# Feed-forward stage: the rounded high half of the hidden activations moves from VectorE to ScalarE, and the mask-count reductions join the VectorE chain

A Trainium2 kernel in raw Bass, reviewed for correctness before it was run.

## The reference

~~~python
import numpy as np
import jax
import jax.numpy as jnp
def _softmax(x, axis=-1):
    return jax.nn.softmax(x, axis=axis)
def _gelu(x):
    return jax.nn.gelu(x, approximate=True)
def _silu(x):
    return jax.nn.silu(x)
def _sigmoid(x):
    return jax.nn.sigmoid(x)
def _layernorm(x, axis=-1, eps=1e-05):
    m = jnp.mean(x, axis=axis, keepdims=True)
    v = jnp.var(x, axis=axis, keepdims=True)
    return (x - m) / jnp.sqrt(v + eps)
def _scatter_add(tgt, idx, src, axis=0):
    return tgt.at[idx].add(src)
def _segment_sum(src, seg, n):
    return jax.ops.segment_sum(src, seg, n)
kernel_name = 'mk_adaln_attn_ffn_d1_seqx_r4_e086ae'
def setup_inputs(seed: int=0):
    np.random.seed(seed)
    _w = jnp.asarray
    def _rec_inputs():
        import jax
        import jax.numpy as jnp
        _rk = jax.random.key(seed)
        x = -0.0002928 + 1 * jax.random.normal(jax.random.fold_in(_rk, 1), (2, 1024, 256), jnp.float32)
        _lenS = 1024 - jax.random.randint(jax.random.fold_in(_rk, 7), (2,), 0, max(1, 1024 // 4) + 1, jnp.int32)
        _lenS2 = 1024 - jax.random.randint(jax.random.fold_in(_rk, 8), (2,), 0, max(1, 1024 // 4) + 1, jnp.int32)
        cond_256 = -0.106481 + 1.03144 * jax.random.normal(jax.random.fold_in(_rk, 11), (2, 64), jnp.float32)
        _validS = jnp.arange(1024)[None, :] < _lenS[:, None]
        _validS2 = jnp.arange(1024)[None, :] < _lenS2[:, None]
        _causal = jnp.tril(jnp.ones((1024, 1024), dtype=bool))
        mask_SxS_bk1 = jnp.broadcast_to(_validS[0:1, :], (1024, 1024))
        return (x, cond_256, mask_SxS_bk1)
    x, cond_256, mask_SxS_bk1 = _rec_inputs()
    def _L0_cond_setup():
        import jax, jax.numpy as jnp
        import numpy as np
        TOP_K = 2
        EPS = 1e-06
        B, S, H, G, E, M = (2, 512, 256, 64, 8, 512)
        key = jax.random.key(seed)
        ks = jax.random.split(key, 16)
        s_h = 1.0 / np.sqrt(H)
        s_g = 1.0 / np.sqrt(G)
        s_m = 1.0 / np.sqrt(M)
        return {'x': jax.random.normal(ks[0], (B, S, H), jnp.float32), 'genre_embed': jax.random.normal(ks[1], (B, 1, G), jnp.float32), 'rms_w': jnp.ones((H,), jnp.float32), 'wg_W': jax.random.normal(ks[2], (H, E), jnp.float32) * s_h, 'wg_b': jnp.zeros((E,), jnp.float32), 'gg_W': jax.random.normal(ks[3], (G, E), jnp.float32) * s_g, 'gg_b': jnp.zeros((E,), jnp.float32), 'W1': jax.random.normal(ks[4], (E, H, M), jnp.float32) * s_h, 'b1': jnp.zeros((E, M), jnp.float32), 'W2': jax.random.normal(ks[5], (E, M, M), jnp.float32) * s_m, 'b2': jnp.zeros((E, M), jnp.float32), 'W3': jax.random.normal(ks[6], (E, M, H), jnp.float32) * s_m, 'b3': jnp.zeros((E, H), jnp.float32)}
    _L0_cond_all = _L0_cond_setup()
    _L0_cond_in = {k: v for k, v in _L0_cond_all.items() if k in ('rms_w', 'wg_W', 'wg_b', 'gg_W', 'gg_b', 'W1', 'b1', 'W2', 'b2', 'W3', 'b3')}
    del _L0_cond_all
    def _L0_attn_setup():
        import jax, jax.numpy as jnp
        import numpy as np
        D_MODEL = 256
        D_FF = 1024
        FFN_H = int(2 * D_FF / 3)
        B, S = (4, 1024)
        LN_EPS = 1e-05
        ATTN_EPS = 1e-06
        def layer_norm(x, g, b):
            mu = jnp.mean(x, axis=-1, keepdims=True)
            var = jnp.mean(jnp.square(x - mu), axis=-1, keepdims=True)
            return (x - mu) * jax.lax.rsqrt(var + LN_EPS) * g + b
        key = jax.random.key(seed)
        ks = jax.random.split(key, 16)
        s = 0.02
        return {'x': jax.random.normal(ks[0], (B, S, D_MODEL), dtype=jnp.float32), 'Wqkv': jax.random.normal(ks[1], (D_MODEL, 3 * D_MODEL), dtype=jnp.float32) * s, 'bqkv': jnp.zeros((3 * D_MODEL,), jnp.float32), 'Wg': jax.random.normal(ks[2], (D_MODEL, FFN_H), dtype=jnp.float32) * s, 'bg': jnp.zeros((FFN_H,), jnp.float32), 'Wu': jax.random.normal(ks[3], (D_MODEL, FFN_H), dtype=jnp.float32) * s, 'bu': jnp.zeros((FFN_H,), jnp.float32), 'Wd': jax.random.normal(ks[4], (FFN_H, D_MODEL), dtype=jnp.float32) * s, 'bd': jnp.zeros((D_MODEL,), jnp.float32), 'g1': jnp.ones((D_MODEL,), jnp.float32), 'b1': jnp.zeros((D_MODEL,), jnp.float32), 'g2': jnp.ones((D_MODEL,), jnp.float32), 'b2': jnp.zeros((D_MODEL,), jnp.float32)}
    _L0_attn_all = _L0_attn_setup()
    _L0_attn_in = {k: v for k, v in _L0_attn_all.items() if k in ('Wqkv', 'bqkv', 'Wg', 'bg', 'Wu', 'bu', 'Wd', 'bd', 'g1', 'b1', 'g2', 'b2')}
    del _L0_attn_all
    def _L0_cond2_setup():
        import jax, jax.numpy as jnp
        import numpy as np
        EPS = 1e-06
        key = jax.random.key(seed)
        ks = jax.random.split(key, 8)
        B, S, E, C = (2, 512, 256, 64)
        x = jax.random.normal(ks[0], (B, S, E), dtype=jnp.float32)
        mask = jnp.triu(jnp.ones((S, S), dtype=bool), k=1)
        conditioning = jax.random.normal(ks[1], (B, C), dtype=jnp.float32)
        sc = 1.0 / np.sqrt(E)
        Wq = jax.random.normal(ks[2], (E, E), dtype=jnp.float32) * sc
        Wk = jax.random.normal(ks[3], (E, E), dtype=jnp.float32) * sc
        Wv = jax.random.normal(ks[4], (E, E), dtype=jnp.float32) * sc
        Wo = jax.random.normal(ks[5], (E, E), dtype=jnp.float32) * sc
        rms_scale = jnp.ones((E,), dtype=jnp.float32)
        Wc = jax.random.normal(ks[6], (2 * E, C), dtype=jnp.float32) * 0.02
        bc = jax.random.normal(ks[7], (2 * E,), dtype=jnp.float32) * 0.02
        return {'x': x, 'mask': mask, 'conditioning': conditioning, 'Wq': Wq, 'Wk': Wk, 'Wv': Wv, 'Wo': Wo, 'rms_scale': rms_scale, 'Wc': Wc, 'bc': bc}
    _L0_cond2_all = _L0_cond2_setup()
    _L0_cond2_in = {k: v for k, v in _L0_cond2_all.items() if k in ('Wq', 'Wk', 'Wv', 'Wo', 'rms_scale', 'Wc', 'bc')}
    del _L0_cond2_all
    def _L0_ffn_setup():
        import jax, jax.numpy as jnp
        import numpy as np
        B, L, D = (4, 256, 256)
        E, H, K = (16, 128, 8)
        EPS = 1e-12
        def _l2norm(v, axis=-1):
            n = jnp.sqrt(jnp.sum(v * v, axis=axis, keepdims=True))
            return v / jnp.maximum(n, EPS)
        if __name__ == '__main__':
            out = reference(**setup_inputs())
            print(out.shape)
        key = jax.random.key(seed)
        ks = jax.random.split(key, 8)
        s = lambda fan_in: 1.0 / np.sqrt(fan_in)
        return {'x': jax.random.normal(ks[0], (B, L, D), jnp.float32), 'gate_w': jax.random.normal(ks[1], (E, D), jnp.float32) * s(D), 'w_gate': jax.random.normal(ks[2], (E, D, H), jnp.float32) * s(D), 'w_up': jax.random.normal(ks[3], (E, D, H), jnp.float32) * s(D), 'w_down': jax.random.normal(ks[4], (E, H, D), jnp.float32) * s(H), 'sw_gate': jax.random.normal(ks[5], (D, H), jnp.float32) * s(D), 'sw_up': jax.random.normal(ks[6], (D, H), jnp.float32) * s(D), 'sw_down': jax.random.normal(ks[7], (H, D), jnp.float32) * s(H)}
    _L0_ffn_all = _L0_ffn_setup()
    _L0_ffn_in = {k: v for k, v in _L0_ffn_all.items() if k in ('gate_w', 'w_gate', 'w_up', 'w_down', 'sw_gate', 'sw_up', 'sw_down')}
    del _L0_ffn_all
    return {'x': x, 'cond_256': cond_256, 'mask_SxS_bk1': mask_SxS_bk1, 'L0_cond_rms_w': _L0_cond_in['rms_w'], 'L0_cond_wg_W': _L0_cond_in['wg_W'], 'L0_cond_wg_b': _L0_cond_in['wg_b'], 'L0_cond_gg_W': _L0_cond_in['gg_W'], 'L0_cond_gg_b': _L0_cond_in['gg_b'], 'L0_cond_W1': _L0_cond_in['W1'], 'L0_cond_b1': _L0_cond_in['b1'], 'L0_cond_W2': _L0_cond_in['W2'], 'L0_cond_b2': _L0_cond_in['b2'], 'L0_cond_W3': _L0_cond_in['W3'], 'L0_cond_b3': _L0_cond_in['b3'], 'L0_attn_Wqkv': _L0_attn_in['Wqkv'], 'L0_attn_bqkv': _L0_attn_in['bqkv'], 'L0_attn_Wg': _L0_attn_in['Wg'], 'L0_attn_bg': _L0_attn_in['bg'], 'L0_attn_Wu': _L0_attn_in['Wu'], 'L0_attn_bu': _L0_attn_in['bu'], 'L0_attn_Wd': _L0_attn_in['Wd'], 'L0_attn_bd': _L0_attn_in['bd'], 'L0_attn_g1': _L0_attn_in['g1'], 'L0_attn_b1': _L0_attn_in['b1'], 'L0_attn_g2': _L0_attn_in['g2'], 'L0_attn_b2': _L0_attn_in['b2'], 'L0_cond2_Wq': _L0_cond2_in['Wq'], 'L0_cond2_Wk': _L0_cond2_in['Wk'], 'L0_cond2_Wv': _L0_cond2_in['Wv'], 'L0_cond2_Wo': _L0_cond2_in['Wo'], 'L0_cond2_rms_scale': _L0_cond2_in['rms_scale'], 'L0_cond2_Wc': _L0_cond2_in['Wc'], 'L0_cond2_bc': _L0_cond2_in['bc'], 'L0_ffn_gate_w': _L0_ffn_in['gate_w'], 'L0_ffn_w_gate': _L0_ffn_in['w_gate'], 'L0_ffn_w_up': _L0_ffn_in['w_up'], 'L0_ffn_w_down': _L0_ffn_in['w_down'], 'L0_ffn_sw_gate': _L0_ffn_in['sw_gate'], 'L0_ffn_sw_up': _L0_ffn_in['sw_up'], 'L0_ffn_sw_down': _L0_ffn_in['sw_down']}
def reference(x, cond_256, mask_SxS_bk1, L0_cond_rms_w, L0_cond_wg_W, L0_cond_wg_b, L0_cond_gg_W, L0_cond_gg_b, L0_cond_W1, L0_cond_b1, L0_cond_W2, L0_cond_b2, L0_cond_W3, L0_cond_b3, L0_attn_Wqkv, L0_attn_bqkv, L0_attn_Wg, L0_attn_bg, L0_attn_Wu, L0_attn_bu, L0_attn_Wd, L0_attn_bd, L0_attn_g1, L0_attn_b1, L0_attn_g2, L0_attn_b2, L0_cond2_Wq, L0_cond2_Wk, L0_cond2_Wv, L0_cond2_Wo, L0_cond2_rms_scale, L0_cond2_Wc, L0_cond2_bc, L0_ffn_gate_w, L0_ffn_w_gate, L0_ffn_w_up, L0_ffn_w_down, L0_ffn_sw_gate, L0_ffn_sw_up, L0_ffn_sw_down):
    import jax
    import jax.numpy as jnp
    def _L0_cond_ref(x, genre_embed, rms_w, wg_W, wg_b, gg_W, gg_b, W1, b1, W2, b2, W3, b3):
        import jax, jax.numpy as jnp
        import numpy as np
        TOP_K = 2
        EPS = 1e-06
        E = W1.shape[0]
        var = jnp.mean(x * x, axis=-1, keepdims=True)
        xn = rms_w * (x * jax.lax.rsqrt(var + EPS))
        gate = xn @ wg_W + wg_b + (genre_embed @ gg_W + gg_b)
        gate_w = jax.nn.softmax(gate, axis=-1)
        topk_w, topk_i = jax.lax.top_k(gate_w, TOP_K)
        cw = jnp.sum(jax.nn.one_hot(topk_i, E, dtype=x.dtype) * topk_w[..., None], axis=-2)
        h1 = jax.nn.relu(jnp.einsum('bsh,ehm->bsem', x, W1) + b1)
        h2 = jax.nn.relu(jnp.einsum('bsem,emn->bsen', h1, W2) + b2)
        out_e = jnp.einsum('bsen,enh->bseh', h2, W3) + b3
        return jnp.einsum('bseh,bse->bsh', out_e, cw)
    def _L0_attn_ref(x, Wqkv, bqkv, Wg, bg, Wu, bu, Wd, bd, g1, b1, g2, b2):
        import jax, jax.numpy as jnp
        import numpy as np
        D_MODEL = 256
        D_FF = 1024
        FFN_H = int(2 * D_FF / 3)
        B, S = (4, 1024)
        LN_EPS = 1e-05
        ATTN_EPS = 1e-06
        def layer_norm(x, g, b):
            mu = jnp.mean(x, axis=-1, keepdims=True)
            var = jnp.mean(jnp.square(x - mu), axis=-1, keepdims=True)
            return (x - mu) * jax.lax.rsqrt(var + LN_EPS) * g + b
        qkv = jnp.einsum('bsd,de->bse', x, Wqkv) + bqkv
        q, k, v = jnp.split(qkv, 3, axis=-1)
        qp = jax.nn.elu(q) + 1.0
        kp = jax.nn.elu(k) + 1.0
        kv = jnp.einsum('bsd,bse->bde', kp, v)
        num = jnp.einsum('bsd,bde->bse', qp, kv)
        k_sum = jnp.sum(kp, axis=1)
        den = jnp.einsum('bsd,bd->bs', qp, k_sum)[..., None]
        attn = num / (den + ATTN_EPS)
        x = layer_norm(x + attn, g1, b1)
        gate = jnp.einsum('bsd,dh->bsh', x, Wg) + bg
        up = jnp.einsum('bsd,dh->bsh', x, Wu) + bu
        ffn = jnp.einsum('bsh,hd->bsd', jax.nn.silu(gate) * up, Wd) + bd
        return layer_norm(x + ffn, g2, b2)
    def _L0_cond2_ref(x, mask, conditioning, Wq, Wk, Wv, Wo, rms_scale, Wc, bc):
        import jax, jax.numpy as jnp
        import numpy as np
        EPS = 1e-06
        B, S, E = x.shape
        H = 16
        D = E // H
        scale = D ** (-0.5)
        def proj(W):
            return (x @ W.T).reshape(B, S, H, D).transpose(0, 2, 1, 3)
        q, k, v = (proj(Wq), proj(Wk), proj(Wv))
        scores = jnp.einsum('bhsd,bhtd->bhst', q, k) * scale
        scores = jnp.where(mask[None, None, :, :], -jnp.inf, scores)
        attn = jax.nn.softmax(scores, axis=-1)
        out = jnp.einsum('bhst,bhtd->bhsd', attn, v)
        out = out.transpose(0, 2, 1, 3).reshape(B, S, E)
        out = out @ Wo.T
        rms = jnp.sqrt(jnp.mean(out * out, axis=-1, keepdims=True) + EPS)
        xn = out / rms * rms_scale
        mod = jax.nn.silu(conditioning) @ Wc.T + bc
        shift, sc = jnp.split(mod, 2, axis=-1)
        xn = xn * (1.0 + sc[:, None, :]) + shift[:, None, :]
        return xn
    def _L0_ffn_ref(x, gate_w, w_gate, w_up, w_down, sw_gate, sw_up, sw_down):
        import jax, jax.numpy as jnp
        import numpy as np
        B, L, D = (4, 256, 256)
        E, H, K = (16, 128, 8)
        EPS = 1e-12
        def _l2norm(v, axis=-1):
            n = jnp.sqrt(jnp.sum(v * v, axis=axis, keepdims=True))
            return v / jnp.maximum(n, EPS)
        if __name__ == '__main__':
            out = reference(**setup_inputs())
            print(out.shape)
        b, l, d = x.shape
        xf = x.reshape(-1, d)
        logits = _l2norm(xf) @ _l2norm(gate_w).T
        scores = jax.nn.sigmoid(logits)
        topk_scores, topk_idx = jax.lax.top_k(scores, K)
        topk_w = topk_scores / jnp.sum(topk_scores, axis=-1, keepdims=True)
        combine = jnp.sum(jax.nn.one_hot(topk_idx, E, dtype=xf.dtype) * topk_w[..., None], axis=1)
        g = jnp.einsum('nd,edh->neh', xf, w_gate)
        u = jnp.einsum('nd,edh->neh', xf, w_up)
        y = jnp.einsum('neh,ehd->ned', jax.nn.silu(g) * u, w_down)
        routed = jnp.einsum('ned,ne->nd', y, combine)
        shared = jax.nn.silu(xf @ sw_gate) * (xf @ sw_up) @ sw_down
        return (routed + shared).reshape(b, l, d)
    x = x + _L0_attn_ref(_L0_cond_ref(x, cond_256[:, None, :], L0_cond_rms_w, L0_cond_wg_W, L0_cond_wg_b, L0_cond_gg_W, L0_cond_gg_b, L0_cond_W1, L0_cond_b1, L0_cond_W2, L0_cond_b2, L0_cond_W3, L0_cond_b3), L0_attn_Wqkv, L0_attn_bqkv, L0_attn_Wg, L0_attn_bg, L0_attn_Wu, L0_attn_bu, L0_attn_Wd, L0_attn_bd, L0_attn_g1, L0_attn_b1, L0_attn_g2, L0_attn_b2)
    x = x + _L0_ffn_ref(_L0_cond2_ref(x, mask_SxS_bk1, cond_256, L0_cond2_Wq, L0_cond2_Wk, L0_cond2_Wv, L0_cond2_Wo, L0_cond2_rms_scale, L0_cond2_Wc, L0_cond2_bc), L0_ffn_gate_w, L0_ffn_w_gate, L0_ffn_w_up, L0_ffn_w_down, L0_ffn_sw_gate, L0_ffn_sw_up, L0_ffn_sw_down)
    return x
_drawn_inputs = setup_inputs
def setup_inputs(seed=0):
    import zlib
    import numpy as np
    out = dict(_drawn_inputs(seed))
    spreads = {'L0_cond_rms_w': (1.0, 0.2),
     'L0_cond_wg_b': (0.0, 0.1),
     'L0_cond_gg_b': (0.0, 0.1),
     'L0_cond_b1': (0.0, 0.1),
     'L0_cond_b2': (0.0, 0.1),
     'L0_cond_b3': (0.0, 0.1),
     'L0_attn_bqkv': (0.0, 0.1),
     'L0_attn_bg': (0.0, 0.497),
     'L0_attn_bu': (0.0, 0.542),
     'L0_attn_bd': (0.0, 0.1),
     'L0_attn_g1': (1.0, 0.2),
     'L0_attn_b1': (0.0, 0.1),
     'L0_attn_g2': (1.0, 0.2),
     'L0_attn_b2': (0.0, 0.1),
     'L0_cond2_rms_scale': (1.0, 0.2)}
    factors = {}
    for name, (base, spread) in spreads.items():
        noise = np.random.default_rng([zlib.crc32(name.encode()), seed]).standard_normal(out[name].shape)
        drawn = base * np.exp(spread * noise) if base else spread * noise
        out[name] = jnp.asarray(drawn.astype(out[name].dtype))
    for name, factor in factors.items():
        out[name] = (out[name] * factor).astype(out[name].dtype)
    return out
~~~

## The kernel before

This version passed the check below.

Parts that the change does not touch are left out, as marked.

~~~python
import math
from contextlib import ExitStack
import concourse.bass as bass
from concourse import mybir
ALU = mybir.AluOpType
ACT = mybir.ActivationFunctionType
F32 = mybir.dt.float32
F32R = mybir.dt.float32r
BF16 = mybir.dt.bfloat16
I32 = mybir.dt.int32
U32 = mybir.dt.uint32
U8 = mybir.dt.uint8
AX = mybir.AxisListType
P = 128
GT = 512
ET = 256
PASSES = ((0, 0), (0, 1), (1, 0))
MASKED = -1e30
class Chain:
    def __init__(self, eng, sem):
        self.eng, self.sem, self.base, self.k = eng, sem, 0, 0
    def on(self, eng):
# ... lines 23 to 28 left out
def adaln_block(nc, d, out):
    T, D = d["x"].shape
    B = d["cond"].shape[0]
    S = T // B
    C = d["cond"].shape[1]
    NT, KC, G = T // P, D // P, T // GT
    TG = GT // P
    NB = NT // B
    E1, _, M1 = d["W1"].shape
    MC = M1 // P
    F = d["Wg"].shape[1]
    FC = -(-F // P)
    FR = F - (FC - 1) * P
    E2, _, H2 = d["w_gate"].shape
    HD = 16
    NH = D // HD
    HC = NH // KC
    LW = D + 2
    QT = S // P
    KB = 32
    NKB = S // KB
    with ExitStack() as ctx:
        def sem(name):
            return ctx.enter_context(nc.semaphore(name))
        def sb(name, shape, dt=F32):
            return ctx.enter_context(nc.sbuf_tensor(name, shape, dt))
        psum = ctx.enter_context(nc.psum_tensor("psum", [P, 8, GT], F32))
# ... lines 56 to 61 left out
        TILES = 2 * T // ET + E1 - 1
        LONG = (TILES + T // ET + 1) * ET
        y_rows = nc.dram_tensor("y_rows", [2 * T + (TILES + 1) * ET, D], F32, kind="Internal").ap()
# ... lines 65 to 71 left out
        def gate_sem(name):
            gate_sems.append(nc.alloc_semaphore(name=name))
# ... lines 74 to 78 left out
        def stage_experts1(held, la_raw, la_in, la_w, la_split, la_rows, la_rin, spare, la_head):
# ... lines 80 to 94 left out
            NW = O3 + MC * D
            PARTS = ((0, O2, KC), (O2, O3, MC), (O3, NW, MC))
            CHUNKS = ((0, O2, 0), (O2, (O2 + O3) // 2, 1), ((O2 + O3) // 2, O3, 1), (O3, NW, 2))
            NC = len(CHUNKS)
            CH = 2 * MC
            CP = CH // 2
            TT = ET // P
            NBLK = TILES * TT
            NB1 = 2 * TT
            NT2 = 2 * NT
            OFFS = NT2 * 3 // 4
            MARK = 2 * T
            MASK = 4 * T * P - P
            SQV = 2
            RUN = (32, 16, 28, 16, 10)
            assert MARK % T == 0 and MARK // P + NT2 <= 256 and P & (P - 1) == 0
            assert TT * D == GT and 2 * ET == GT and KC * ET == GT
            with ExitStack() as st:
                def sbl(name, shape, dt=F32):
                    return st.enter_context(nc.sbuf_tensor(name, shape, dt))
# ... lines 115 to 145 left out
                W_OFF = NT2 * P
                W_END = W_OFF + NT2 * 3 * (NBLK - NB1)
# ... lines 148 to 152 left out
                SPANS = (slice(0, NB1), slice(NB1, NBLK))
# ... lines 154 to 335 left out
                def _(act):
# ... lines 337 to 342 left out
                    def logits_out(g):
                        act.wait_ge(flat, g + 1)
                        act.activation(lgT[:, g * GT:(g + 1) * GT], ps[(0, 2, 5, 6)[g]][0:E1, :], ACT.Copy).then_inc(flat_out, 1)
                    for i in range(NT - SQV):
                        if i % TG == 0:
# ... lines 348 to 360 left out
                    def weights_hi(par, c, loads):
                        o, o_end, n = CHUNKS[c]
                        act.wait_ge(win[n], 16 * loads)
                        act.activation(half_of(par, 0, c), raw[:, o:o_end], ACT.Copy).then_inc(whi, 1)
                    act.wait_ge(zeroed, 6)
                    for c in range(NC):
# ... lines 367 to 378 left out
                    def rows_hi(n):
                        act.wait_ge(xturned, n + 1)
                        act.activation(xs[0][:, :, :], ps[5][:, :].rearrange("p (k t) -> p k t", k=KC),
                                       ACT.Copy).then_inc(xhi, 1)
                    def step(n, e, first, later):
                        def evacuate(layer):
# ... lines 385 to 670 left out
        def query_high(act, q_hi, u, ready, done, before=0):
            m, g = query_of(u)
            act.wait_ge(ready, before + u + 1)
            act.activation(q_hi[:, m, g * GT:(g + 1) * GT].bitcast(F32R), query_bank(u), ACT.Copy).then_inc(done, 1)
        def query_low(dve, q_hi, q_lo, u, ready, done, before=0):
            m, g = query_of(u)
# ... lines 677 to 679 left out
        def stage_linear_attention(qp, ff_raw, ff_in, ff_w, ff_b, ff_head, la_rin, w, wsp, bkv, gb, second, la_head):
# ... lines 681 to 692 left out
            with ExitStack() as st:
                def sbl(name, shape, dt=F32):
                    return st.enter_context(nc.sbuf_tensor(name, shape, dt))
                bq = sbl("la_bq", [P, KC])
                qe_sb, qr_sb = sbl("la_qesb", [P, 2, GT]), sbl("la_qrsb", [P, 2, GT])
                KS = 3
                k32, ke_sb = sbl("la_k32", [P, KS, D]), sbl("la_kesb", [P, KS, D])
                KT = 3
# ... lines 701 to 708 left out
                NQ = KC * G
                OL = NB // TG
                KLAG = 2
# ... lines 712 to 731 left out
                def _(sp):
# ... lines 733 to 738 left out
                    for v, s_ in zip(ff_b, ("bg", "bu")):
                        sp.dma_start(v[:, 0:FC - 1], d[s_ + "_cols"]).then_inc(ff_bin, 16)
                        sp.dma_start(v[0:FR, FC - 1:FC], d[s_][(FC - 1) * P:F].rearrange("(p a) -> p a", a=1),
                                     allow_slow_non_contiguous=True).then_inc(ff_bin, 16)
# ... lines 743 to 839 left out
                def _(act):
                    def halves(g):
                        act.wait_ge(gathered[g], 16 * 2)
                        for i in range(g * TG, (g + 1) * TG):
                            act.activation(y[:, i, :], y[:, i, :], ACT.Copy, scale=top2[:, i, 0:1]).then_inc(half, 1)
                    def hi(n):
                        k, sl = split_at(n)
                        act.wait_ge(turned, n0 + n + 1)
                        act.activation(act_hi[:, k, sl], turned_bank(n), ACT.Copy).then_inc(hi_done, 1)
                    def query(n):
                        act.wait_ge(qps, n + 1)
# ... lines 851 to 856 left out
                    def query_hi(n):
                        m, sl = split_at(n)
                        act.wait_ge(qsum, n + 1)
                        act.activation(qp[0][:, m, sl], qr_sb[:, n % 2, :], ACT.Copy).then_inc(qhi, 1)
                    def keys(i):
                        act.wait_ge(kt, i + 1)
                        if i >= KT:
                            act.wait_ge(kvps, i - KT + 1)
                        act.activation(kt_s[i % KT][0][:, D:2 * D], ps[3 + i % 2][:, D:2 * D], ACT.Copy).then_inc(vhi, 1)
                        if i >= KS:
                            act.wait_ge(klo, i - KS + 1)
# ... lines 868 to 870 left out
                    def sums_out(b):
                        act.wait_ge(kvps, (b + 1) * NB)
                        for c in range(KC):
                            if b:
                                act.wait_ge(kvdone, (b - 1) * KC + c + 1)
                            act.activation(kv32[:, c, :], ps[5 + c][:, 0:LW], ACT.Copy).then_inc(kvout, 1)
                    halves(0)
                    for k in range(KC):
                        hi(k)
                    for n in range(2):
                        act.wait_ge(ff_in[n], 16)
                        act.activation(ff_w[n][0][:, :, 0:F], ff_raw[n][:, :, :], ACT.Copy).then_inc(ff_hi, 1)
                    act.wait_ge(bq_in, 16)
                    for i in range(NT):
# ... lines 885 to 910 left out
                def _(pool):
# ... lines 912 to 918 left out
                    for n in range(2):
                        pool.memset(ff_b[n][:, FC - 1:FC], 0.0).then_inc(ones, 1)
                    pool.memset(minus[:, :], -1.0).then_inc(ones, 1)
                    for n in range(2):
# ... lines 923 to 1071 left out
        def stage_feed_forward(qp, raw, mask_rows, mask_home, w, b_, ff_head, pj_raw, pj_in, xk, gb, free, wq, qsplit, qps, q_hi, qhi, rawd, at):
# ... lines 1073 to 1084 left out
            with ExitStack() as st:
                def sbl(name, shape, dt=F32):
                    return st.enter_context(nc.sbuf_tensor(name, shape, dt))
                wd = [sbl(f"ff_wd{h}", [P, FC, D], F32R) for h in "hl"]
                sl_sb, h32 = sbl("ff_silusb", [P, 2, GT]), sbl("ff_h32sb", [P, 2, GT])
                HS = KC * T // GT
# ... lines 1091 to 1096 left out
                NS = G * FC
                COUNTED = {g * FC + m: (g - 1) * 4 + n for g in (1, 2) for n, m in enumerate((0, 2, 3, 5))}
                assert len(COUNTED) == QT
                L1 = G - 1
                def low_part(eng, s):
                    eng.wait_ge(hhi, s + 1)
                    eng.tensor_tensor(hh[1][:, s % HS, :], h32[:, s % 2, :], hh[0][:, s % HS, :], ALU.subtract).then_inc(hsp, 1)
                @block.sync
                def _(sp):
                    sp.wait_ge(padded, 1)
                    sp.dma_start(rawd[:, 0:FC - 1, :],
                                 d["Wd"][0:(FC - 1) * P].rearrange("(c p) n -> p c n", p=P)).then_inc(d_in, 16)
                    sp.dma_start(rawd[0:FR, FC - 1, :], d["Wd"][(FC - 1) * P:F]).then_inc(d_in, 16)
                    for n, name in enumerate(("g2", "be2", "bd")):
                        sp.dma_start(gb[:, n, :], d[name].partition_broadcast(P)).then_inc(gin, 16)
# ... lines 1112 to 1115 left out
                    for n, rows_of in enumerate(mask_rows):
                        sp.dma_start(mask_home(n).bitcast(I32),
                                     d["mask"].rearrange("(q p) t -> p q t", p=P)[:, rows_of, :]).then_inc(mask_in[n], 16)
                @block.tensor
                def _(pe):
                    def up(s):
                        if s > 2:
                            pe.wait_ge(h32d, s - 1 if s > 3 else 1)
                        ff_up(pe, w, s, hps)
                    def down(g):
                        if g == 0:
                            pe.wait_ge(wsp, 1)
                        pe.wait_ge(hsp, (g + 1) * FC)
                        for j in range(TG):
                            i = g * TG + j
                            if i >= 2:
                                pe.wait_ge(used, i - 1)
                            for n, (m, (a, b)) in enumerate((m, p) for m in range(FC) for p in PASSES):
                                last = pe.matmul(ps[4 + i % 2][:, 0:D], hh[a][:, (g * FC + m) % HS, j * P:(j + 1) * P],
                                                 wd[b][:, m, :], start=n == 0, stop=n == 3 * FC - 1)
                            last.then_inc(ops, 1)
                            if g == L1 - 1 and j == 0:
                                count_keys()
# ... lines 1139 to 1165 left out
                            last = pe.transpose(ps[6 + k % 2][:, j * P:(j + 1) * P],
                                                y[:, L1 * TG + j, k * P:(k + 1) * P], ident[:, :])
                            if j == TG - 1:
                                last.then_inc(turned, 1)
                    for g in range(G):
                        for m in range(2, FC):
                            up(g * FC + m)
                        if g + 1 < G:
                            for m in range(2):
                                up((g + 1) * FC + m)
                            down(g)
                            if g:
                                turn(g - 1)
                    pe.wait_ge(qsplit, 2)
                    for u in range(KC):
                        pe.wait_ge(h32d, NS - 1 + u)
                        query_product(pe, wq, u, qps)
                    down(L1)
                    for u in range(KC, 2 * KC):
                        query_product(pe, wq, u, qps)
                    pe.wait_ge(lo_done, n0 + L1 * KC)
                    for j in range(TG):
                        turn_last(j)
                @block.scalar
                def _(act):
                    def hi(g):
                        sl = slice(g * GT, (g + 1) * GT)
                        for k in range(KC):
                            act.wait_ge(turned, n0 + g * KC + k + 1)
                            act.activation(act_hi[:, k, sl], ps[6 + k % 2], ACT.Copy).then_inc(hi_done, 1)
                    def take_root(g):
                        sl = slice(g * TG, (g + 1) * TG)
                        act.wait_ge(rreq, g + 1)
                        act.activation(rstd[:, sl], rstd[:, sl], ACT.Sqrt).then_inc(root, 1)
                    act.wait_ge(bin_, 16 * 4)
                    for s in range(NS):
                        g, m = s // FC, s % FC
                        act.wait_ge(hps, 2 * s + 1)
                        if s >= 2:
                            act.wait_ge(h32d, s - 1)
                        act.activation(sl_sb[:, s % 2, :], ff_banks(s)[0], ACT.Silu,
                                       bias=bg[:, m:m + 1]).then_inc(sil, 1)
                        if g and m == 2:
                            take_root(g - 1)
                        if g and m == 3:
                            norm_group(act, y, g - 1, rstd, shift, shifted, scaled)
                        if g >= 2 and m == 1:
                            hi(g - 2)
                        if g == 1 and m == FC - 1:
                            act.wait_ge(pj_in, 48)
                            act.activation(wq[0][:, :, :], pj_raw[:, 0, :, :], ACT.Copy).then_inc(qsplit, 1)
                        if g == L1 and m == 2:
                            act.activation(at.identb[:, :], ident[:, :], ACT.Copy).then_inc(at.ready, 1)
                    for u in range(KC):
                        query_high(act, q_hi, u, qps, qhi)
                    act.wait_ge(hps, 2 * NS)
                    for n, home in enumerate((at.wk, at.wv)):
                        act.activation(home[0], pj_raw[:, n + 1, :, :], ACT.Copy).then_inc(at.weights, 1)
                    for i in range(L1 * TG, NT):
                        if i == NT - 1:
                            query_high(act, q_hi, KC, qps, qhi)
                        act.wait_ge(rreq, L1 + i - L1 * TG + 1)
                        act.activation(rstd[:, i:i + 1], rstd[:, i:i + 1], ACT.Sqrt).then_inc(root, 1)
                        if i == L1 * TG + 1:
                            hi(L1 - 1)
                        if i < NT - 1:
                            act.wait_ge(inverted, i - L1 * TG + 1)
                            act.activation(y[:, i, :], y[:, i, :], ACT.Copy, scale=rstd[:, i:i + 1]).then_inc(spread, 1)
                    act.activation(at.idle[:, :], ident[:, 0:1], ACT.Exp)
                    hi(L1)
                    query_high(act, q_hi, KC + 1, qps, qhi)
                @block.gpsimd
                def _(pool):
                    def constants():
                        pool.memset(at.one[:, :], 1.0).then_inc(at_ones, 1)
                        pool.iota(at.rank[:, :], pattern=[[1, NKB]], base=0, channel_multiplier=0,
                                  allow_small_or_imprecise_dtypes=True).then_inc(at_ones, 1)
                        owns = ((at.own8, HC, HD), (at.own4, HB, KB))
                        for own, heads, size in owns:
                            pool.memset(own[:, :], 1.0).then_inc(at_ones, 1)
                        pool.wait_ge(at_ones, 4)
                        for own, heads, size in owns:
                            pool.affine_select(out=own[:, :], in_=own[:, :], compare_op=ALU.is_ge, fill=0.0,
                                               base=0, pattern=[[-size, heads]], channel_multiplier=1).then_inc(at_ones, 1)
                        pool.wait_ge(at_ones, 6)
# ... lines 1251 to 1255 left out
                        for b in range(B):
                            pool.tensor_tensor(at.vb[:, b, :, :, HD], at.own4[:, :].unsqueeze(1).to_broadcast([P, 4, HB]),
                                               at.one[:, 0:4 * HB].rearrange("p (n h) -> p n h", n=4), ALU.mult).then_inc(at.ready, 1)
                    pool.memset(rawd[:, FC - 1, :], 0.0).then_inc(padded, 1)
                    for s in range(NS):
                        g, m = s // FC, s % FC
                        if s < NS - 2:
                            low_part(pool, s)
                        if g == 2 and m == 0:
                            pool.wait_ge(qsplit, 1)
                            pool.tensor_tensor(wq[1][:, :, :], pj_raw[:, 0, :, :], wq[0][:, :, :], ALU.subtract).then_inc(qsplit, 1)
                        if g == 1 and m == 2:
                            constants()
                        if m % 2 and s < 4 * G:
                            r = s // 2 // 2
                            sl = slice(r * TG, (r + 1) * TG)
                            if s // 2 % 2 == 0:
                                pool.wait_ge(gin, 48)
                                pool.tensor_tensor(y[:, sl, :], y[:, sl, :], group_rows(gb[:, 2, :]), ALU.add).then_inc(biased, 1)
                            else:
                                pool.wait_ge(xin[r], 16)
                                pool.tensor_tensor(xk[:, sl, :], xk[:, sl, :], group_rows(gb[:, 1, :]), ALU.add).then_inc(xbiased, 1)
                    sl = slice((L1 - 1) * TG, L1 * TG)
                    pool.wait_ge(scaled, L1)
                    pool.tensor_tensor(y[:, sl, :], y[:, sl, :], group_rows(gb[:, 0, :]), ALU.mult).then_inc(gained, 1)
                    pool.wait_ge(gained, 1)
                    pool.wait_ge(xbiased, L1)
                    pool.tensor_tensor(y[:, sl, :], y[:, sl, :], xk[:, sl, :], ALU.add).then_inc(joined, 1)
                    for n, home in enumerate((at.wk, at.wv)):
                        pool.wait_ge(at.weights, n + 1)
                        pool.tensor_tensor(home[1], pj_raw[:, n + 1, :, :], home[0], ALU.subtract).then_inc(at.wsp, 1)
                    pool.wait_ge(xbiased, G)
                    for j in range(TG - 1):
                        i = L1 * TG + j
                        pool.wait_ge(spread, j + 1)
                        pool.tensor_tensor(y[:, i, :], y[:, i, :], xk[:, i, :], ALU.add).then_inc(joined, 1)
                @block.vector
                def _(dve):
                    ch = dve_chain.on(dve)
                    def hidden(s):
                        m = s % FC
                        dve.wait_ge(sil, s + 1)
                        dve.wait_ge(hps, 2 * s + 2)
                        if s >= 2:
                            dve.wait_ge(hsp, s if s == NS - 1 else s - 1)
                        dve.scalar_tensor_tensor(out=h32[:, s % 2, :], in0=ff_banks(s)[1],
                                                 scalar=bu[:, m:m + 1], in1=sl_sb[:, s % 2, :],
                                                 op0=ALU.add, op1=ALU.mult).then_inc(h32d, 1)
                        dve.wait_ge(h32d, s + 1)
                        if s >= HS:
                            dve.wait_ge(ops, ((s - HS) // FC + 1) * TG)
                        dve.tensor_copy(hh[0][:, s % HS, :], h32[:, s % 2, :]).then_inc(hhi, 1)
                        if s >= NS - 2:
                            low_part(dve, s)
                    def lo(g):
                        sl = slice(g * GT, (g + 1) * GT)
                        for k in range(KC):
                            dve.wait_ge(hi_done, n0 + g * KC + k + 1)
                            dve.tensor_tensor(act_lo[:, k, sl], ps[6 + k % 2], act_hi[:, k, sl],
                                              ALU.subtract).then_inc(lo_done, 1)
                    def add(g):
                        dve.wait_ge(biased, g + 1)
                        for i in range(g * TG, (g + 1) * TG):
                            dve.wait_ge(ops, i + 1)
                            dve.tensor_tensor(y[:, i, :], ps[4 + i % 2][:, 0:D], y[:, i, :], ALU.add).then_inc(used, 1)
                            if g == L1 - 1 and i % TG < TG - 1:
                                (live_count, live_order, live_list)[i % TG]()
                        for i in range(g * TG, (g + 1) * TG):
                            dve.wait_ge(used, i + 1)
                            last = dve.bn_stats(stats[:, i, :], y[:, i, :])
                        ch.link(last)
                        for i in range(g * TG, (g + 1) * TG):
                            last = dve.bn_aggr(mv[:, i, :], stats[:, i, :])
                        ch.link(last)
                        sl = slice(g * TG, (g + 1) * TG)
                        norm_root(ch, rreq, mv[:, sl, 1], rstd[:, sl], 1e-5)
                    def count(q):
                        n = 0 if q < mask_rows[0].stop else 1
                        dve.wait_ge(mask_in[n], 16)
                        dve.tensor_reduce(free[:, q, :], mask_home(n)[:, q - mask_rows[n].start, :].bitcast(U8)
                                          .rearrange("p (j t) -> p j t", t=KB), AX.X, ALU.add)
                    def norm(g):
                        shift_group(ch, g, mv, rstd, shift, root, shifted)
                    def gain(g):
                        dve.wait_ge(scaled, g + 1)
                        dve.wait_ge(xbiased, g + 1)
                        gain_group(ch, y, g, gb[:, 0, :], xk[:, g * TG:(g + 1) * TG, :]).then_inc(normed, 1)
                    def add_last(j):
                        i = L1 * TG + j
                        dve.wait_ge(ops, i + 1)
                        dve.tensor_tensor(y[:, i, :], ps[4 + i % 2][:, 0:D], y[:, i, :], ALU.add).then_inc(used, 1)
                        dve.wait_ge(used, i + 1)
                        ch.link(dve.bn_stats(stats[:, i, :], y[:, i, :]))
                        ch.link(dve.bn_aggr(mv[:, i, :], stats[:, i, :]))
                        norm_root(ch, rreq, mv[:, i:i + 1, 1], rstd[:, i:i + 1], 1e-5)
                    def norm_last(j):
                        i = L1 * TG + j
                        ch.link(dve.scalar_tensor_tensor(out=y[:, i, :], in0=y[:, i, :], scalar=mv[:, i, 0:1], in1=gb[:, 0, :],
                                                         op0=ALU.subtract, op1=ALU.mult))
                        dve.wait_ge(root, L1 + j + 1)
                        if j < TG - 1:
                            dve.reciprocal(rstd[:, i:i + 1], rstd[:, i:i + 1]).then_inc(inverted, 1)
                            return
                        ch.link(dve.reciprocal(rstd[:, i:i + 1], rstd[:, i:i + 1]))
                        dve.scalar_tensor_tensor(out=y[:, i, :], in0=y[:, i, :], scalar=rstd[:, i:i + 1], in1=xk[:, i, :],
                                                 op0=ALU.mult, op1=ALU.add).then_inc(normed, 1)
                    def free_keys():
                        ch.link(dve.tensor_scalar(free[:, :, :], free[:, :, :], -1.0, float(KB), ALU.mult, ALU.add))
                        dve.tensor_reduce(at.keys[:, :], free[:, :, :].rearrange("p q j -> p j q"), AX.X, ALU.add).then_inc(seen, 1)
                        ch.link(dve.tensor_reduce(at.cnt[:, :], free[:, :, :], AX.X, ALU.add))
                        ch.link(dve.reciprocal(at.pen[:, :], at.cnt[:, :]))
                        dve.tensor_scalar(at.pen[:, :], at.pen[:, :], 0.0, None, ALU.mult).then_inc(at.penned, 1)
                    def live_count():
                        dve.wait_ge(counts_ps, 1)
                        dve.wait_ge(at_ones, 2)
                        dve.tensor_scalar(at.lv[:, :], ps[7][:, 0:NKB], 0.0, None, ALU.is_gt).then_inc(seen, 1)
                        dve.wait_ge(seen, 2)
                        ch.link(dve.tensor_reduce(at.nl[:, :], at.lv[:, :], AX.X, ALU.add))
                        ch.link(dve.tensor_scalar(at.nl[:, :], at.nl[:, :], 1.0, None, ALU.max))
                        ch.link(dve.tensor_copy(at.n_live[:, :], at.nl[:, :]))
                        ch.link(dve.tensor_scalar(at.rb[:, :], at.lv[:, :], 1000.0, -900.0, ALU.mult, ALU.add))
                        ch.link(dve.tensor_tensor(at.rb[:, :], at.rb[:, :], at.rank[:, :], ALU.subtract))
                    def live_order():
# ... lines 1379 to 1388 left out
                    for s in range(NS):
                        g, m = s // FC, s % FC
                        hidden(s)
                        if g == L1 and m == 0:
# ... lines 1393 to 1423 left out
        def stage_attention(q_hi, homes, mask_rows, mask_home, v_tok, wq, qps, qhi, at, load_ahead, pre, loaded, e2_raw, e2_in):
# ... lines 1425 to 1440 left out
            LAG = 2
            SP_ = 2 * G
            HS = 4
            e2_split = sem("e2_split")
            OL = G // B
# ... lines 1446 to 1448 left out
            with ExitStack() as st:
                def sbl(name, shape, dt=F32):
                    return st.enter_context(nc.sbuf_tensor(name, shape, dt))
                NQP = G * KC
                QB = NQP // 2
                SCALE = float(HD) ** -0.5
# ... lines 1455 to 1521 left out
                def _(pe):
# ... lines 1523 to 1574 left out
                    with pe.Fori(0, n_blocks) as j:
# ... lines 1576 to 1596 left out
                        values(j, NI - 1)
                    def turn(g, first_bank, done, free, n):
                        if first_bank == 0:
                            pe.wait_ge(rows_set, n_blocks * NI + g * TG)
                        for k in range(KC):
                            if g:
                                pe.wait_ge(free, n + (g - 1) * KC + k + 1)
                            for j in range(TG):
                                last = pe.transpose(ps[first_bank + k % 2][:, j * P:(j + 1) * P],
                                                    xc[:, g * TG + j, k * P:(k + 1) * P], ident[:, :])
                            last.then_inc(done, 1)
                    def product(g):
                        pe.wait_ge(lo_done, n0 + (g + 1) * KC)
                        for i in tiles_of(g):
                            if i >= 2:
                                pe.wait_ge(copied, i - 1)
                            for n, (k, (a, b)) in enumerate((k, p) for k in range(KC) for p in PASSES):
                                last = pe.matmul(ps[2 + i % 2][:, 0:D], actT[a][:, k, i * P:(i + 1) * P],
                                                 w[b][:, k, :], start=n == 0, stop=n == 3 * KC - 1)
                            last.then_inc(ops, 1)
                            if i % TG == TG // 2 - 1 and g + 1 < G:
                                turn(g + 1, 0, turned, lo_done, n0)
# ... lines 1619 to 1637 left out
                    def up(s, step, e):
# ... lines 1639 to 1641 left out
                        for v, (o, bank) in enumerate(((0, ps[s % 2]), (OU, ps[2 + s % 2]))):
                            pe.wait_ge((esil, h32d)[v], step + 1)
                            for n, (k, (a, b)) in enumerate((k, p) for k in range(KC) for p in PASSES):
                                last = pe.matmul(bank[:, :], e2_w[par][a][:, o + k * H2:o + (k + 1) * H2],
# ... lines 1646 to 1698 left out
                def _(act):
                    act.nop().then_inc(ptc, 2)
                    def block_hi(j):
                        jt = block_at(act, j)
                        act.activation(xt[0], act_hi[:, :, :].rearrange("p k (b s) -> p (k b) s", b=B)
                                       [:, :, bass.ds(jt * KB, KB)].unsqueeze(2).to_broadcast([P, KC * B, 4, KB]), ACT.Copy).then_inc(xhi, 1)
                    def mask_block(j):
                        jt = block_at(act, j)
# ... lines 1707 to 1710 left out
                    def keys_hi(j):
                        act.wait_ge(kps, j + 1)
                        act.activation(kt[0][:, :, :].rearrange("p n t -> p (n t)"), ps[7][:, 0:KC * B * KB], ACT.Copy).then_inc(khi, 1)
                    def exponentials(j, i):
                        act.wait_ge(zed, j * NI + i + 4)
# ... lines 1716 to 1719 left out
                    def weights_out(j, i):
                        act.wait_ge(tps, j * NI + i + 1)
                        if i >= 2:
                            act.wait_ge(pvps, j * NI + i - 1)
                        act.activation(pT[:, i % 2, :], ps[3 + i % 2], ACT.Copy).then_inc(ptc, 1)
                    n = live_blocks(act)
                    with act.Fori(0, n) as j:
# ... lines 1727 to 1741 left out
                    def hi(g, banks, wait, done, n):
                        sl = slice(g * GT, (g + 1) * GT)
                        for k in range(KC):
                            act.wait_ge(wait, n + g * KC + k + 1)
                            act.activation(act_hi[:, k, sl], ps[banks + k % 2], ACT.Copy).then_inc(done, 1)
                    def logits_out(g):
                        act.wait_ge(lflat, g + 1)
                        act.activation(lgT[:, g * GT:(g + 1) * GT], ps[7][0:E2, :], ACT.Copy).then_inc(flat_out, 1)
                    def squares(g, ready, per, sums, done):
                        for i in tiles_of(g):
                            if per and i % TG == TG // 2 and g + 1 < G:
                                hi(g + 1, 0, turned, hi_done, n0)
                            if per and i % 2 == 0:
                                for j in (i, i + 1):
                                    act.wait_ge(ops, j + 1)
                                    act.activation(xc[:, j, :], ps[2 + j % 2][:, 0:D], ACT.Copy).then_inc(copied, 1)
                            act.wait_ge(ready, i + 1 if per else g + 1)
                            if i >= 2:
# ... lines 1760 to 1786 left out
                    def body(s, step, *_):
                        if s is None:
                            return
                        act.wait_ge(hps, 2 * step + 1)
                        act.wait_ge(h32d, step + 1)
                        act.activation(sl_sb[:, s % 2, :], ps[s % 2][:, :], ACT.Silu).then_inc(esil, 1)
                    hidden_steps(act, body)
                @block.gpsimd
                def _(pool):
# ... lines 1796 to 1832 left out
                    def body(s, step, *_):
                        if s is None:
                            return
                        pool.wait_ge(hhi, step + 1)
                        pool.tensor_tensor(hh[1][:, s % HS, :], h32[:, s % 2, :], hh[0][:, s % HS, :],
                                           ALU.subtract).then_inc(hsp, 1)
                    hidden_steps(pool, body)
                @block.vector
                def _(dve):
# ... lines 1842 to 1846 left out
                    def block_lo(j):
                        jt = block_at(dve, j)
                        dve.tensor_copy(xt[1], act_lo[:, :, :].rearrange("p k (b s) -> p (k b) s", b=B)
                                        [:, :, bass.ds(jt * KB, KB)].unsqueeze(2).to_broadcast([P, KC * B, 4, KB])).then_inc(xlo, 1)
                    def keys_lo(j):
                        dve.wait_ge(khi, j + 1)
# ... lines 1853 to 1865 left out
                    def maximum(j, i):
                        dve.wait_ge(sps, j * NI + i + 1)
                        dve.tensor_reduce(mn[:, i, :], ps[i % 3].rearrange("p (h t) -> p h t", t=KB), AX.X, ALU.max).then_inc(red, 1)
                    def new_maximum(j, i):
                        dve.wait_ge(red, j * NI + i + 1)
                        dve.tensor_tensor(mn[:, i, :], mn[:, i, :], mx[:, i, :], ALU.max).then_inc(mnew, 1)
                    def shift(j, i):
# ... lines 1873 to 1875 left out
                        dve.tensor_tensor(z[:, i % 3, :].rearrange("p (h t) -> p h t", t=KB), ps[i % 3].rearrange("p (h t) -> p h t", t=KB),
                                          mn[:, i, :].unsqueeze(2).to_broadcast([P, NH, KB]), ALU.subtract).then_inc(zed, 1)
                    def add(j, i):
                        dve.wait_ge(scaled, j * NI + i + 1)
# ... lines 1880 to 1928 left out
                    def hidden(s, step, later):
# ... lines 1930 to 1933 left out
                        dve.tensor_tensor(h32[:, s % 2, :], ps[2 + s % 2][:, :], sl_sb[:, s % 2, :],
                                          ALU.mult).then_inc(h32d, 1)
                        dve.wait_ge(h32d, step + 3)
                        dve.tensor_copy(hh[0][:, s % HS, :], h32[:, s % 2, :]).then_inc(hhi, 1)
                    dve.nop().then_inc(h32d, 2)
                    dve.nop().then_inc(used, 4)
                    dve.wait_ge(loaded, 16 * 6)
# ... lines 1941 to 2034 left out
        mask_rows = (slice(0, QT // 2 + 1), slice(QT // 2 + 1, QT))
        def mask_home(n):
            words = (mask_rows[n].stop - mask_rows[n].start) * (S // 4)
            return ff_raw[n][:, :, :].rearrange("p k n -> p (k n)")[:, 0:words].rearrange("p (q t) -> p q t", t=S // 4)
# ... lines 2039 to 2047 left out
        HB, NI = NH // 4, B * QT
# ... lines 2049 to 2087 left out
def kernel(**inputs):
# ... lines 2089 to 2119 left out
    d = {k[3:]: nc.dram_tensor(k, v.shape, mb.dt.from_np(v.dtype), kind="ExternalInput").ap()
         for k, v in arrays.items()}
    out = nc.dram_tensor("out", d["x"].shape, mb.dt.float32, kind="ExternalOutput").ap()
# ... lines 2123 to 2126 left out
~~~

## The change

The feed-forward stage splits each hidden tile `h32` into a float32r high part `hh[0]` and a low part `hh[1]`. The high-part copy leaves VectorE, which also carries the products, layer norm and mask counts. ScalarE now makes it right after the SiLU of the same step, waiting on `h32d` for the product and on `ops` for the ring slot. VectorE then no longer waits for its own product each step, so the mask-count reductions are linked into the VectorE chain to keep their order with `free_keys`.

~~~diff
--- before.py
+++ after.py
@@ -1204,8 +1204,12 @@
                         if s >= 2:
                             act.wait_ge(h32d, s - 1)
                         act.activation(sl_sb[:, s % 2, :], ff_banks(s)[0], ACT.Silu,
                                        bias=bg[:, m:m + 1]).then_inc(sil, 1)
+                        act.wait_ge(h32d, s + 1)
+                        if s >= HS:
+                            act.wait_ge(ops, ((s - HS) // FC + 1) * TG)
+                        act.activation(hh[0][:, s % HS, :], h32[:, s % 2, :], ACT.Copy).then_inc(hhi, 1)
                         if g and m == 2:
                             take_root(g - 1)
                         if g and m == 3:
                             norm_group(act, y, g - 1, rstd, shift, shifted, scaled)
@@ -1300,12 +1304,8 @@
                             dve.wait_ge(hsp, s if s == NS - 1 else s - 1)
                         dve.scalar_tensor_tensor(out=h32[:, s % 2, :], in0=ff_banks(s)[1],
                                                  scalar=bu[:, m:m + 1], in1=sl_sb[:, s % 2, :],
                                                  op0=ALU.add, op1=ALU.mult).then_inc(h32d, 1)
-                        dve.wait_ge(h32d, s + 1)
-                        if s >= HS:
-                            dve.wait_ge(ops, ((s - HS) // FC + 1) * TG)
-                        dve.tensor_copy(hh[0][:, s % HS, :], h32[:, s % 2, :]).then_inc(hhi, 1)
                         if s >= NS - 2:
                             low_part(dve, s)
                     def lo(g):
                         sl = slice(g * GT, (g + 1) * GT)
@@ -1331,10 +1331,10 @@
                         norm_root(ch, rreq, mv[:, sl, 1], rstd[:, sl], 1e-5)
                     def count(q):
                         n = 0 if q < mask_rows[0].stop else 1
                         dve.wait_ge(mask_in[n], 16)
-                        dve.tensor_reduce(free[:, q, :], mask_home(n)[:, q - mask_rows[n].start, :].bitcast(U8)
-                                          .rearrange("p (j t) -> p j t", t=KB), AX.X, ALU.add)
+                        ch.link(dve.tensor_reduce(free[:, q, :], mask_home(n)[:, q - mask_rows[n].start, :].bitcast(U8)
+                                                  .rearrange("p (j t) -> p j t", t=KB), AX.X, ALU.add))
                     def norm(g):
                         shift_group(ch, g, mv, rstd, shift, root, shifted)
                     def gain(g):
                         dve.wait_ge(scaled, g + 1)
~~~

## The check

The check is the build for the chip, then a run in the instruction-level simulator with its race detector on. The run must end, and the outputs must be finite and agree with the reference within bounds. The ways it can end:

A. it passes
B. a data race: two accesses to the same memory (SBUF, PSUM or DRAM) that nothing orders, a PSUM bank conflict among them
C. a semaphore race: a wait that different increments can meet, or an increment or clear that is not ordered with a wait and can change what the wait sees
D. deadlock or hang: instructions wait on each other for ever, whether the build finds the cycle, the simulator stops, or the run times out
E. NaN or inf turns up in an output or on the way
F. wrong values: finite, but they differ from the reference by more than the check allows
G. a read of memory that was never written or still holds another tile's data, or an access out of bounds
H. the build refuses the kernel: no space, an operand or instruction that the hardware rules do not allow, or a check of the builder such as low-precision accumulation
I. the chip stops the program with an error

## The review, before the run

Sizes: T=2048, D=256 and F=682 give KC=2, G=4, TG=4, FC=6, NS=24 and HS=8.

**`h32`, two slots.** VectorE writes slot s%2. ScalarE now reads it after `act.wait_ge(h32d, s + 1)`, and GpSimd reads it in `low_part` after `hhi >= s+1`. The rewrite two steps later waits for `hsp >= s-1`. That is `low_part(s-2)`, which itself waited for ScalarE's copy s-2 through `hhi`, so both readers are covered. For s=23 the wait is `hsp >= 23`: 22 GpSimd increments plus VectorE's one, with no spare increment to meet it early. Safe.

**`hh[0]`, eight slots.** Copies 8–13 wait for `ops >= 4`, 14–19 for 8, and 20–23 for 12. Slots 0–5 belong to group 0, the tiles of s=6–11 to group 1, and s=12–15 to group 2, so each wait covers the old reader. `down(g)` waited for `hsp >= 6(g+1)`, so GpSimd's old read of the slot is covered too. PE sees the new data through `hhi`, then `hsp`.

**First use of the `hh` slots and the stage boundary.** Whatever VectorE was ordered behind at the product also holds for ScalarE, because it waits for that product's `h32d`. Later reuse of `h32` storage follows `low_part(23)`, which waits for `hhi >= 24`.

**Semaphores.** `hhi` is now incremented by ScalarE alone, 24 times. `h32d` stays VectorE only and `ops` stays PE only. VectorE loses its own `ops` waits, but its `add` already waits for every tile.

**Cycles.** New edge: ScalarE's extra work after SiLU s now follows product s. Product s needs `sil >= s+1` (already issued), `hps >= 2s+2` and `hsp >= s-1`, none of which needs ScalarE's later work at step s.
- At s=8 ScalarE waits for `ops >= 4`. `down(0)` follows `up(7)` and needs `used` up to 2 from `add(0)`. The old product code also waited for `ops` at s=8, so `add(0)` must already precede it. The same reasoning covers s=14 and s=20.
- At m=1, `hi(g-2)` waits for `turn(g-2)`, behind `down(g-1)` and VectorE's `add(g-1)`. Product s is done by then.
- At m=2 and m=3, `take_root` and `norm_group` follow the copy. A cycle needs VectorE to call `norm` before the m=2 product or `gain` before the m=3 product. Those calls are in omitted lines. The loop starts each trip with `hidden(s)`, and the counts sit at m=0, 2, 3 and 5, which suggests `add` at m=1 and `gain` at m=4.
- At s=11 the `pj_in` wait comes after copy 11, so GpSimd's `qsplit` wait at s=12 is not circular.

**VectorE's own ordering.** The deleted `dve.wait_ge(h32d, s + 1)` also retired all earlier VectorE work each step. The Trainium skill's VectorE page says queue order alone does not make a same-engine read-after-write safe. The unlinked `count` reductions depended on it: count 7 at s=17 was retired at s=18 before `free_keys`. They are now in `ch.link`. Visible `add`, `free_keys`, `live_count`, `add_last` and `norm_last` use links, `used`, `seen` or `root`. `low_part(dve, 22)` waits for `hhi >= 23`, so it sees its product.

**Values and build.** ScalarE already writes other high parts with `ACT.Copy`, such as `act_hi` and `qp[0]`. The low part subtracts the stored high value, so the split stays consistent. The Trainium skill's ScalarE page puts copy in every table set. The copy touches no PSUM, so it adds no bank conflict.

**Least trusted place.** The omitted VectorE trip body could hold another unlinked pair, such as the `wd` split behind `wsp`, that leaned on the deleted wait. It also holds the `norm` and `gain` trip numbers.

Chances: A 81%, B 8%, C 1%, D 6%, E 1%, F 1%, G 1%, H 1%, I 0%.

Forecast: A

## The result

The version passed the check. It also gave the right result on a Trainium2 chip.

## An earlier try

An earlier version of this change failed with a data race:

~~~text
RaceCondition: Single-core race (core 0)
READ(at_free) without proper synchronization with prior op WRITE(at_free) which is DVE instruction #626, but this READ is only synchronized with DVE instructions through #625.
Prior Instruction I-6926 : DVE TensorReduce wait:S[ff_mask1]>=16 out=[dt.float32@at_free_set+224:[[256, 128], [1, 32]]] in=[dt.uint8@ff_raw1_set+2048:[[5456, 128], [32, 32], [1, 32]]] op=AluOpType.add axis=AxisListType.X 
Current Instruction I-6931 : DVE TensorScalarPtr out=[dt.float32@at_free_set:[[256, 128], [1, 256]]] in=[dt.float32@at_free_set:[[256, 128], [1, 256]], -1, 32] op0=AluOpType.mult reverse0=False op1=AluOpType.add reverse1=False apply_transpose=False is_tensor_scalar_addr=False is_scalar_tensor_tensor=False is_tensor_tensor_scan=False negate_second_output=False  update:S[dve_chain]++1
~~~

From that version to this one:

~~~diff
--- before.py
+++ after.py
@@ -1326,20 +1326,20 @@
                         ch.link(last)
                         for i in range(g * TG, (g + 1) * TG):
                             last = dve.bn_aggr(mv[:, i, :], stats[:, i, :])
                         ch.link(last)
                         sl = slice(g * TG, (g + 1) * TG)
                         norm_root(ch, rreq, mv[:, sl, 1], rstd[:, sl], 1e-5)
                     def count(q):
                         n = 0 if q < mask_rows[0].stop else 1
                         dve.wait_ge(mask_in[n], 16)
-                        dve.tensor_reduce(free[:, q, :], mask_home(n)[:, q - mask_rows[n].start, :].bitcast(U8)
-                                          .rearrange("p (j t) -> p j t", t=KB), AX.X, ALU.add)
+                        ch.link(dve.tensor_reduce(free[:, q, :], mask_home(n)[:, q - mask_rows[n].start, :].bitcast(U8)
+                                                  .rearrange("p (j t) -> p j t", t=KB), AX.X, ALU.add))
                     def norm(g):
                         shift_group(ch, g, mv, rstd, shift, root, shifted)
                     def gain(g):
                         dve.wait_ge(scaled, g + 1)
                         dve.wait_ge(xbiased, g + 1)
                         gain_group(ch, y, g, gb[:, 0, :], xk[:, g * TG:(g + 1) * TG, :]).then_inc(normed, 1)
                     def add_last(j):
                         i = L1 * TG + j
                         dve.wait_ge(ops, i + 1)
~~~

## Which parts matter

Each of these was run through the same check:

- the change without its part at lines 1208 to 1208 (from `if g and m == 2:`) of the kernel before: deadlocked ("DeadlockException: Deadlock detected! / simulate(): machine quiescent with 55 timeline(s) still parked — deadlock: /   core 0 I-5825: parked on DeviceAcquire { device: Engine { engine: PE, component: WAIT_STAGE }, role: OTHER, parts: DeviceParts { mask: 65535, mode: 0 } }")
- the change without its part at lines 1304 to 1307 (from `dve.wait_ge(h32d, s + 1)`) of the kernel before: failed with a data race ("RaceCondition: Single-core race (core 0) / WRITE(qp) without proper synchronization with prior op WRITE(qp) which is DVE instruction #564, but this WRITE is only synchronized with DVE instructions through #563. / Prior Instruction I-6771 : DVE TensorCopy wait:S[ff_h32]>=1 out=[dt.float32r@qp_set:[[8192, 128], [1, 512]]] in=[dt.float32@ff_h32sb_set:[[1024, 128], [1, 512]]]  update:S[ff_hhi]++1")
- the change without its part at lines 1335 to 1336 (from `dve.tensor_reduce(free[:, q, :], mask_home(n)[:, q - mask_rows[n].star`) of the kernel before: failed with a data race ("RaceCondition: Single-core race (core 0) / READ(at_free) without proper synchronization with prior op WRITE(at_free) which is DVE instruction #626, but this READ is only synchronized with DVE instructions through #625. / Prior Instruction I-6926 : DVE TensorReduce wait:S[ff_mask1]>=16 out=[dt.float32@at_free_set+224:[[256, 128], [1, 32]]] in=[dt.uint8@ff_raw1_set+2048:[[5456, 128], [32, 32], [1, 32]]] op=AluOpType.add axis=AxisListType.X ")

## Why

The change moves one writer, and each of its three parts is decided by a run.

**The high copy must have one producer, and it must exist.** `hhi` is now incremented only by ScalarE, in `act.activation(hh[0][:, s % HS, :], h32[:, s % 2, :], ACT.Copy).then_inc(hhi, 1)`. Without the four added ScalarE lines the run deadlocked.
- In code order, VectorE's product at s=2 stands behind `hsp >= 1`.
- The first `hsp` increment is GpSimd's `low_part(pool, 0)`, behind `hhi >= 1`, which nothing then raises.
- PE's `up(4)` waits for `h32d >= 3`, and `h32d` stops at 2. The parked instruction in the message is on PE; its trip is not counted out here.

**The old copy had to go.** With both copies present, the detector reported a `WRITE(qp)` against the prior DVE TensorCopy with `wait:S[ff_h32]>=1`. That wait value is the s=0 copy, so `hh[0]` lies in the `qp` storage. The message as printed does not name the second writer's engine. The ScalarE copy at s=0 fits: both would write slot 0 after `h32d >= 1`, with nothing between them.

**The copy reads a finished product.** `act.wait_ge(h32d, s + 1)` orders it behind the product. The rewrite of the same `h32` slot at s+2 waits for `hsp >= s+1`, or for `hsp >= 23` when that rewrite is step 23. Step s's low part must be done by then, and it waited for `hhi >= s+1`, so both readers are covered. Without the `h32d >= s + 1` wait, no visible line would order the read behind product s; not run.

**Slot reuse in `hh[0]`.** `act.wait_ge(ops, ((s - HS) // FC + 1) * TG)` gives 4 for s=8–13, 8 for s=14–19 and 12 for s=20–23, which matches the groups of the old tiles. PE also issues `down(0)`, `down(1)` and `down(2)` before `up(8)`, `up(14)` and `up(20)`, and the SiLU waits on `hps` from those. Whether the `ops` wait is needed at all was not run.

**The deleted wait did a second job.** In the kernel before, `dve.wait_ge(h32d, s + 1)` made VectorE wait for its own product on every step, and so for the reductions queued before it. The earlier try dropped that wait and left `count` unlinked. `free_keys` then failed: its `tensor_scalar` over all of `free` was synchronised only through DVE #625, while #626 was the reduction writing `at_free_set+224`.
- 224 is 7 × 32, so this is `count(7)`, the last mask row. The input offset agrees: (7 − 5) × 1024 bytes = 2048.
- By `COUNTED`, q=7 belongs to s=17.

`ch.link(dve.tensor_reduce(...))` puts that write on the chain that the later reads follow. The run without this part gave the same message.

**What the evidence does not settle.** The message says the failing read was synchronised through DVE #625, and by `COUNTED` the other seven reductions come at earlier steps than `count(7)`, so that read was already ordered behind them. Whether any of the seven needs its link for another reason was not run. The call sites of `norm` and `gain` and the body of `link` are in omitted lines. The pass shows that no cycle stopped the run and that the detector reported no further pair. Nothing shows whether the move saves time.

## On a chip

The kernel gave the right result on a Trainium2 chip, but one right run does not prove every ordering. The Trainium skill's VectorE page reports stale same-engine reads measured on trn2 where no semaphore stood between two consecutive instructions, and it says that one intervening VectorE instruction removed them. The chain link orders a read-after-write on the same engine here. Whether the two instructions are consecutive depends on omitted lines, and whether the unlinked form would go wrong on the chip was not run.

## The review in hindsight

The review was right, and the deciding step was "The deleted `dve.wait_ge(h32d, s + 1)` also retired all earlier VectorE work each step." It named "count 7 at s=17" as the write that depended on that wait. The earlier try failed on exactly this write: offset 224 in `at_free`.

The single-producer account also held: "`hhi` is now incremented by ScalarE alone, 24 times". The runs with either half of the move left out ended in a deadlock and in a race.

The trip numbers of `add` and `gain` were inferred from the spacing of the counts, and those of `norm` and `gain` were left in the least trusted place, which was fair because those lines are omitted. One point was left on the table: PE's order, with `down(0)` before `up(8)`, closes the s=8, s=14 and s=20 cases from visible lines, without appealing to where the old code waited.

## What to carry to other kernels

When an engine loses a wait on its own semaphore, list what else that wait retired, such as any earlier write on that engine that is read or overwritten later, or any earlier read whose source is rewritten later, without an order of its own. When a copy moves between engines, move its increment and its slot waits with it, and remove the old copy. Keeping both here was a write race, and keeping neither ended in a deadlock.
